# A change to a kernel

A Trainium2 kernel in raw Bass. Each change is traced through the code before it is run; then its result is given, and at the end why.

## The inputs

The reference program's inputs, by name, type and shape:

~~~text
x: float32 [8, 512, 512]
ctx_768: float32 [8, 77, 384]
L0_xattn_Wq: float32 [512, 512]
L0_xattn_Wk: float32 [384, 512]
L0_xattn_Wv: float32 [384, 512]
L0_xattn_Wo: float32 [512, 512]
L0_xattn_bo: float32 [512]
L0_ffn_clip_x: float32 [1]
L0_ffn_clip_down: float32 [1]
L0_ffn_w_gate: float32 [1408, 512]
L0_ffn_w_up: float32 [1408, 512]
L0_ffn_w_down: float32 [512, 1408]
~~~

## The kernel

This version passes the check below. Parts that the changes do not touch are left out, as marked.

~~~python
import concourse.bass as bass
from concourse import mybir
from contextlib import ExitStack
class Chain:
    def __init__(self, nc, ctx):
        self.nc, self.ctx = nc, ctx
        self.sems, self.count = {}, {}
        self.queue = {k: [] for k in ("pe", "act", "dve", "pool", "sp")}
        self.seen = {k: {} for k in self.queue}
    def add(self, engine, fn, waits=(), sig=None, by=1):
        need = []
        for tok in waits:
            if tok is None:
                continue
            name, value = tok
            if self.seen[engine].get(name, 0) < value:
                self.seen[engine][name] = value
                need.append((self.sems[name], value))
        sem = None
        if sig is not None:
            if sig not in self.sems:
                self.sems[sig] = self.ctx.enter_context(self.nc.semaphore(sig))
                self.count[sig] = 0
            sem = self.sems[sig]
            self.count[sig] += by
        self.queue[engine].append((need, fn, sem, by))
        return (sig, self.count[sig]) if sig is not None else None
    def dma(self, engine, out, in_, waits, sig):
        f32, f32r = mybir.dt.float32, mybir.dt.float32r
        out, in_ = (v.bitcast(f32) if v.dtype == f32r else v for v in (out, in_))
        return self.add(engine, lambda e: e.dma_start(out, in_), waits, sig, 16)
    def run(self, engine, e):
        for need, fn, sem, by in self.queue[engine]:
            for s, v in need:
                e.wait_ge(s, v)
            ins = fn(e)
            if sem is not None:
                ins.then_inc(sem, by)
class Tokens(dict):
    def get(self, key):
        return None if isinstance(key, int) and key < 0 else self[key]
def block_kernel(nc, x, xT, ctxT, Wq, Wk, Wv, Wo, bo, clip_x, clip_h, w_gate, w_up, w_down, out):
    f32, f32r, bf16 = mybir.dt.float32, mybir.dt.float32r, mybir.dt.bfloat16
    ALU, ACT, AX = mybir.AluOpType, mybir.ActivationFunctionType, mybir.AxisListType
    NB, L, H, D, I = 8, 77, 8, 512, 1408
    NT, NI = 32, 11
    HL = H * L
    MAGIC = 12582912.0
    EPS = 1e-5
    DEPTH = 6
    ctx = ExitStack()
    with ctx:
        c = Chain(nc, ctx)
        add, dma = c.add, c.dma
        def sb(stack, name, shape, dt=f32):
            return stack.enter_context(nc.sbuf_tensor(name, shape, dt))
        def dram(name, shape, dt):
            return nc.dram_tensor(name, shape, dt, kind="Internal").ap()
        vd = dram("v_halves", (NB * L, 2, D), f32)
# ... lines 60 to 87 left out
        sm8 = sb(ctx, "sm8", [128, 2, H])
        rs8 = sb(ctx, "rs8", [128, 2, H])
        clips = sb(ctx, "clips", [1, 2])
        sge = sb(ctx, "sge", [1, 2])
# ... lines 92 to 100 left out
        xTr = sb(early, "xTr", [128, 4, 512])
        xTs = sb(early, "xTs", [128, 2, 4, 512], f32r)
        XR = 9
        xn = sb(early, "xn", [128, XR, D])
        wos = sb(early, "wos", [128, 2, 4, D], f32r)
        kst = sb(early, "kst", [128, NB, 4, 2 * L])
        setup = ExitStack()
        wkr = sb(setup, "wkr", [128, 3, D])
        ctr = sb(setup, "ctr", [128, 3, NB * L])
        wqr = sb(setup, "wqr", [128, 4, D])
        wks = sb(setup, "wks", [128, 2, 3, D], f32r)
        cts = sb(setup, "cts", [128, 2, 3, NB * L], f32r)
        wvs = sb(setup, "wvs", [128, 2, 3, D], f32r)
        vst = sb(setup, "vst", [128, 2, 2, D], f32r)
        wor = sb(setup, "wor", [128, 4, D])
        wvr = sb(setup, "wvr", [128, 3, D])
        setup.close()
        late = ExitStack()
        UR = 3
        P = sb(late, "P", [128, UR, 640])
        qs = sb(late, "qs", [128, 2, 4, 512])
        RR = 3
        wint = sb(late, "wint", [128, I], bf16)
        wstg = sb(late, "wstg", [128, 2, NI, 128], bf16)
        os_ = sb(late, "os", [128, 2, 4, 512], f32r)
        x1 = sb(late, "x1", [128, RR, D])
        n2 = sb(late, "n2", [128, RR, D])
        vbd = sb(late, "vbd", [128, 2, 8, 128], f32r)
        pts = sb(late, "pts", [128, 2, 5, 512], f32r)
        wraw = sb(late, "wraw", [128, 2, I])
        late.close()
        early.close()
        tail = ExitStack()
        wgu = sb(tail, "wgu", [128, 4 * 2 * I], bf16)
        n2b = sb(tail, "n2b", [128, 2, 4, D])
        qb = sb(tail, "qb", [128, 4, D], bf16)
        nT = sb(tail, "nT", [128, 2, 4, 512], bf16)
        SR = 3
        sil = sb(tail, "sil", [128, SR, 512])
        wd = sb(tail, "wd", [128, NI, D], bf16)
        h = sb(tail, "h", [128, DEPTH, NI, 512])
        tail.close()
        QO = ctx.enter_context(nc.psum_tensor("QO", [128, 1024], f32))
        SP = ctx.enter_context(nc.psum_tensor("SP", [128, 1024], f32))
        PTP = ctx.enter_context(nc.psum_tensor("PTP", [128, 1024], f32))
        WOP = ctx.enter_context(nc.psum_tensor("WOP", [128, 512], f32))
        MI = ctx.enter_context(nc.psum_tensor("MI", [128, 512], f32))
        state = {"use": 0, "banks": [QO[:, 0:512], QO[:, 512:1024], PTP[:, 0:512], PTP[:, 512:1024]],
                 "free": [()] * 4}
        def three(ps, pairs):
            def fn(e):
                n = len(pairs)
                for i, (lh, ll, rh, rl) in enumerate(pairs):
                    e.matmul(ps, lh, rh, start=(i == 0), stop=False)
                    e.matmul(ps, lh, rl, start=False, stop=False)
                    m = e.matmul(ps, ll, rh, start=False, stop=(i == n - 1))
                return m
            return fn
        def qo_bank(pairs_of, width, rows, waits):
            at = state["use"] % len(state["banks"])
            state["use"] += 1
            bank = state["banks"][at][0:rows, 0:width]
            return at, bank, add("pe", three(bank, pairs_of), [*state["free"][at], *waits], "qo_mm")
        def qo_product(pairs_of, width, rows, waits, outs, out_waits):
            at, bank, t = qo_bank(pairs_of, width, rows, waits)
            for k, (view, hi, lo) in enumerate(outs(bank)):
                th = add("act", lambda e, a=hi, b=view: e.activation(a, b, ACT.Copy), [t, *out_waits],
                         "qo_hi")
                tl = add("dve", lambda e, a=lo, b=view, h_=hi: e.tensor_tensor(
                    a, b, h_.bitcast(f32), ALU.subtract), [th, *out_waits], "qo_lo")
                last = (th, tl)
            state["free"][at] = (last[1],)
            return last
        def copy(engine, dst, src, waits, sig):
            if engine == "act":
                return add("act", lambda e: e.activation(dst, src, ACT.Copy), waits, sig)
            return add(engine, lambda e: e.tensor_copy(dst, src), waits, sig)
        def less(engine, dst, a, b, waits, sig):
            return add(engine, lambda e: e.tensor_tensor(dst, a, b.bitcast(f32), ALU.subtract), waits, sig)
        t_wq = dma("sp", wqr[:, :, :], Wq.rearrange("(k p) n -> p k n", p=128), [], "ld_wq")
        t_ctx = dma("sp", ctr[:, :, :], ctxT.rearrange("(k p) n -> p k n", p=128), [], "ld_ctx")
        t_wk = dma("sp", wkr[:, :, :], Wk.rearrange("(k p) n -> p k n", p=128), [], "ld_wk")
        xT_v = xT.rearrange("(k p) n -> p k n", p=128)
        def load_xT(b, waits):
            return dma("sp", xTr[:, :, :], xT_v[:, :, b * 512:(b + 1) * 512], waits, "ld_xT")
        t_xT = {0: load_xT(0, [])}
        t_wv = dma("sp", wvr[:, :, :], Wv.rearrange("(k p) n -> p k n", p=128), [], "ld_wv")
        x_v = x.rearrange("(t p) d -> t p d", p=128)
        t_xn = Tokens()
        def load_xn(n, waits):
            t_xn[n] = dma("sp", xn[:, n % XR, :], x_v[n], waits, f"ld_xn{n % XR}")
        load_xn(0, [])
        t_wo = dma("sp", wor[:, :, :], Wo.rearrange("(k p) n -> p k n", p=128), [], "ld_wo")
# ... lines 194 to 209 left out
        def colsum(e):
            for k in range(4):
                m = e.matmul(WOP[:, :], ones[:, :], wqr[:, k, :], start=(k == 0), stop=(k == 3))
            return m
# ... lines 214 to 220 left out
        def k_part(half, j):
            s = slice(half * 308, half * 308 + 308)
            w = slice(j * 128, j * 128 + 128)
            b4 = slice(4 * half, 4 * half + 4)
            pairs = [(wks[:, 0, k, w], wks[:, 1, k, w], cts[:, 0, k, s], cts[:, 1, k, s])
                     for k in range(3)]
            at, bank, t = qo_bank(pairs, 308, 128, [t_ctxl, t_wkl])
            state["free"][at] = tuple(
                copy(engine, kst[64 * g:64 * g + 64, b4, j, L * g:L * g + L],
                     bank[64 * g:64 * g + 64, :].rearrange("p (b l) -> p b l", b=4), [t, t_kz], "K_" + engine)
                for g, engine in enumerate(("act", "dve")))
            return state["free"][at]
        t_wql, t_xTs = [], {0: []}
        def split_first_xT(k0):
            for k, eng in ((k0, "dve"), (k0 + 1, "pool")):
                t = copy("act", xTs[:, 0, k, :], xTr[:, k, :], [t_xT[0]], "xT_hi")
                t = less(eng, xTs[:, 1, k, :], xTr[:, k, :], xTs[:, 0, k, :], [t], "xT_lo_" + eng)
                t_xTs[0] = t_xTs[0][-1:] + [t]
        split_first_xT(0)
        for m in range(8):
            if m < 4:
                t = add("dve", lambda e, k=m: e.scalar_tensor_tensor(
                    out=wqr[:, k, :], in0=WOP[:, :], scalar=-1.0 / D, in1=wqr[:, k, :],
                    op0=ALU.mult, op1=ALU.add), [t_cs], "wq_c")
            t_kl = k_part(m // 4, m % 4)
            if m < 4:
                t = copy("act", wqs[:, 0, m, :], wqr[:, m, :], [t], "sp_hi")
                t_wql = [less("pool", wqs[:, 1, m, :], wqr[:, m, :], wqs[:, 0, m, :], [t], "wq_lo")]
            elif m == 4:
                split_first_xT(2)
                t_xT[1] = load_xT(1, t_xTs[0])
        t_c = ("wq_c", 4)
        state["banks"] = state["banks"][0:2]
        t_v = Tokens()
        def v_rows(r):
            m = min(128, NB * L - r * 128)
            w = slice(r * 128, r * 128 + m)
            pairs = [(cts[:, 0, k, w], cts[:, 1, k, w], wvs[:, 0, k, :], wvs[:, 1, k, :])
                     for k in range(3)]
            last = qo_product(pairs, 512, m, [t_wvl, t_ctxl], lambda bank: [
                (bank, vst[0:m, r % 2, 0, :], vst[0:m, r % 2, 1, :])], [t_v.get(r - 2)])
            t_v[r] = dma("sp", vd[r * 128:r * 128 + m], vst[0:m, r % 2], list(last), f"st_v{r % 2}")
        t_qh, t_S, t_sub, t_PT, t_PV, t_pl, t_Wo = [Tokens() for _ in range(7)]
        t_vb, t_exp, t_norm, t_r8, t_xb, t_x1, t_x1s, t_n2, t_n2s, t_am, t_mv2, t_r2 = [
            Tokens() for _ in range(12)]
        t_ph = Tokens()
        t_bn1, t_q, t_oss, t_st2, t_wmx, t_wsc = [Tokens() for _ in range(6)]
        def q_chunk(b, m):
            w = slice(m * 128, m * 128 + 128)
            pairs = [(wqs[:, 0, k, w], wqs[:, 1, k, w], xTs[:, 0, k, :], xTs[:, 1, k, :])
                     for k in range(4)]
            at, bank, t_qh[b, m] = qo_bank(pairs, 512, 128, [*t_wql, *t_xTs[b]])
            t_q[b] = copy("act", qs[:, b % 2, m, :], bank,
                          [t_qh[b, m], t_S.get(4 * (b - 2) + 3), t_ctxl, *t_wql], "q_out")
            state["free"][at] = (t_q[b],)
        BLOCKS = [(0, 0), (1, 0), (1, 1), (2, 1), (2, 2), (3, 2), (3, 3), (4, 3)]
        def load_vb(b):
            at = 0
            while at < HL:
                hh, l0, ch, p0 = at // L, at % L, at // 128, at % 128
                n = min(L - l0, 128 - p0)
                blk = BLOCKS.index((ch, hh // 2))
                t = dma("sp", vbd[p0:p0 + n, :, blk, (hh % 2) * 64:(hh % 2) * 64 + 64],
                        vd[b * L + l0:b * L + l0 + n, :, hh * 64:hh * 64 + 64],
                        [t_v[(b * L + L - 1) // 128], t_v[b * L // 128], t_PV.get(b - 1), t_vb["zero"]], "ld_vb")
                at += n
            t_vb[b] = t
        def S(n):
            b, t = n // 4, n % 4
            w = slice(t * 128, t * 128 + 128)
            def fn(e):
                for j in range(4):
                    o = SP[:, (j // 2) * 512 + (j % 2) * 154:(j // 2) * 512 + (j % 2) * 154 + 154]
                    m = e.matmul(o, qs[:, b % 2, j, w], kst[:, b, j, :], start=(j % 2 == 0), stop=True,
                                 skip_group_check=True)
                return m
            t_S[n] = add("pe", fn, [t_q[b], *t_kl, t_sub.get(n - 1)], "S_mm")
        S4 = SP[:, :].rearrange("p (a c) -> p a c", a=2)[:, :, 0:308].rearrange(
            "p a (h l) -> p a h l", h=4)
        t_mx, t_ag1, t_sum, t_rec = [Tokens() for _ in range(4)]
        def soft_max(n):
            mx = mx8[:, n % 2, :].rearrange("p (a h) -> p a h", a=2)
            t_mx[n] = add("dve", lambda e: e.reduce_max(mx, S4, AX.X), [t_S[n], t_sub.get(n - 2)],
                          "sm_max")
        def soft_sub(n):
            u = P[:, n % UR, 0:HL].rearrange("p (a h l) -> p a h l", a=2, h=4)
            mb = mx8[:, n % 2, :].rearrange("p (a h) -> p a h", a=2).unsqueeze(3).broadcast_to(
                [128, 2, 4, L])
            t_sub[n] = add("dve", lambda e: e.tensor_tensor(u, S4, mb, ALU.subtract),
                           [t_mx[n], t_PT.get(n - UR), t_wkl, t_ctxl], "sm_sub")
        def soft_exp(n):
            t_exp[n] = add("act", lambda e: e.activation(P[:, n % UR, 0:HL], P[:, n % UR, 0:HL], ACT.Exp,
                                                         scale=r8[:, n:n + 1]),
                           [t_sub[n], t_r8[n]], "sm_exp")
        def soft_sum(n):
            u = P[:, n % UR, 0:HL].rearrange("p (h l) -> p h l", h=H)
            t_sum[n] = add("dve", lambda e: e.reduce_sum(sm8[:, n % 2, :], u, AX.X), [t_exp[n]], "sm_sum")
        def soft_rec(n):
            t_rec[n] = add("dve", lambda e: e.reciprocal(rs8[:, n % 2, :], sm8[:, n % 2, :]),
                           [t_sum[n], t_norm.get(n - 2)], "sm_rec")
        def soft_norm(n):
            u = P[:, n % UR, 0:HL].rearrange("p (h l) -> p h l", h=H)
            rb = rs8[:, n % 2, :].unsqueeze(2).broadcast_to([128, H, L])
            t_norm[n] = add("pool", lambda e: e.tensor_tensor(u, u, rb, ALU.mult), [t_rec[n]], "sm_nrm")
        def PT(n):
            b, t = n // 4, n % 4
            def fn(e):
                for k in range(5):
                    m = e.transpose(PTP[:, k * 128:k * 128 + 128], P[:, n % UR, k * 128:k * 128 + 128],
                                    identF[:, :])
                return m
            t_PT[n] = add("pe", fn, [t_norm[n], t_pl.get(n - 1), t_pz, t_idF, *t_kl], "PT")
        PT_src = PTP[:, 0:640].rearrange("p (k c) -> p k c", k=5)
        def PT_high(n):
            b, t = n // 4, n % 4
            w = slice(t * 128, t * 128 + 128)
            t_ph[n] = copy("act", pts[:, 0, :, w], PT_src, [t_PT[n], t_PV.get(b - 1), t_wol, t_wvl], "PT_hi")
        def PT_low(n):
            w = slice(n % 4 * 128, n % 4 * 128 + 128)
            t_pl[n] = less("dve", pts[:, 1, :, w], PT_src, pts[:, 0, :, w], [t_ph[n]], "PT_lo")
        def PV(b, j):
            pairs = [(vbd[:, 0, i, :], vbd[:, 1, i, :], pts[:, 0, ch, :], pts[:, 1, ch, :])
                     for i, (ch, jj) in enumerate(BLOCKS) if jj == j]
            last = qo_product(pairs, 512, 128, [t_pl[4 * b + 3], t_vb[b]], lambda bank: [
                (bank, os_[:, 0, j, :], os_[:, 1, j, :])], [t_Wo.get(4 * b - 1)] + t_flat)
            t_oss[b, j] = last[1]
            t_PV[b] = ("qo_mm", c.count["qo_mm"])
        def wo_bank(n):
            return {28: SP[:, 0:512], 29: SP[:, 512:1024], 31: PTP[:, 0:512]}.get(n, WOP[:, :])
        def wo(n):
            b, t = n // 4, n % 4
            w = slice(t * 128, t * 128 + 128)
            free = t_x1.get(n - 1) if n < 28 else (t_sub[31], None, t_x1[27], t_pl[31])[n - 28]
            for j in range(4):
                def fn(e, j=j):
                    e.matmul(wo_bank(n), os_[:, 0, j, w], wos[:, 0, j, :], start=(j == 0), stop=False)
                    e.matmul(wo_bank(n), os_[:, 0, j, w], wos[:, 1, j, :], start=False, stop=False)
                    return e.matmul(wo_bank(n), os_[:, 1, j, w], wos[:, 0, j, :], start=False,
                                    stop=(j == 3))
                t_Wo[n] = add("pe", fn, [t_oss[b, j], t_wol, free, t_c], "Wo_mm")
        def first_stats(n):
            t_bn1[n] = add("dve", lambda e: e.bn_stats(out=bn1[:, n % 2, :], in_=xn[:, n % XR, :]),
                           [t_xn[n]], "st1")
        def first_aggr(n):
            t_ag1[n] = add("dve", lambda e: e.bn_aggr(out=mv1[:, n, :], in_=bn1[:, n % 2, :]),
                           [t_bn1[n]], "ag1")
        def first_scale(n):
            t1 = add("pool", lambda e: e.tensor_scalar(va[:, n:n + 1], mv1[:, n, 1:2], EPS, 64.0,
                                                       ALU.add, ALU.mult), [t_ag1[n]], "va")
            t_r8[n] = add("pool", lambda e: e.tensor_tensor(r8[:, n:n + 1], va[:, n:n + 1], mhalf[:, :],
                                                            ALU.pow), [t1, t_mh], "r8")
        def first_bias(n):
            t_xb[n] = add("pool", lambda e: e.tensor_tensor(xn[:, n % XR, :], xn[:, n % XR, :],
                                                            bob[:, :], ALU.add), [t_bn1[n], t_bo], "xb")
        def residual(n):
            k = n % RR
            t_x1[n] = add("dve", lambda e: e.tensor_tensor(x1[:, k, :], wo_bank(n), xn[:, n % XR, :],
                                                           ALU.add),
                          [t_Wo[n], t_xb[n], t_x1s.get(n - RR), t_n2.get(n - RR)] + t_flat, "x1")
            t_x1s[n] = dma("sp", x1d[n], x1[:, k, :], [t_x1[n]], f"st_x1_{k}")
        def second_stats(n):
            t_st2[n] = add("dve", lambda e: e.bn_stats(out=bn2[:, n % 2, :], in_=x1[:, n % RR, :]),
                           [t_x1[n]], "st2")
        def second_aggr(n):
            t_mv2[n] = add("dve", lambda e: e.bn_aggr(out=mv2[:, n, :], in_=bn2[:, n % 2, :]), [t_st2[n]],
                           "ag2")
        def second_scale(n):
            t1 = add("pool", lambda e: e.tensor_scalar(vb[:, n:n + 1], mv2[:, n, 1:2], EPS, 1.0,
                                                       ALU.add, ALU.mult), [t_mv2[n]], "vb")
            t2 = add("pool", lambda e: e.tensor_tensor(r2[:, n:n + 1], vb[:, n:n + 1], mhalf[:, :],
                                                       ALU.pow), [t1, t_mh], "r2")
            t_r2[n] = add("pool", lambda e: e.tensor_scalar(mr2[:, n:n + 1], mv2[:, n, 0:1],
                                                            r2[:, n:n + 1], -1.0, ALU.mult, ALU.mult),
                          [t2], "mr2")
        def normed(n):
            k = n % RR
            t_n2[n] = add("act", lambda e: e.activation(n2[:, k, :], x1[:, k, :], ACT.Identity,
                                                        bias=mr2[:, n:n + 1], scale=r2[:, n:n + 1]),
                          [t_r2[n], t_n2s.get(n - RR), t_am.get(n - RR)], "n2")
            t_n2s[n] = dma("sp", n2d[n], n2[:, k, :], [t_n2[n]], f"st_n2_{k}")
        def largest(n):
            t_am[n] = add("dve", lambda e: e.tensor_reduce(amx[:, n:n + 1], n2[:, n % RR, :], AX.X,
                                                           ALU.max, apply_absolute_value=True),
                          [t_n2[n]], "amx")
        t_xhs = {}
        def split_hi(b, k):
            t_xhs[b, k] = copy("act", xTs[:, 0, k, :], xTr[:, k, :], [t_xT[b], t_qh[b - 1, 3]], "xT_hi")
        def split_lo(b, k, engine="pool"):
            t = less(engine, xTs[:, 1, k, :], xTr[:, k, :], xTs[:, 0, k, :], [t_xhs[b, k]],
                     "xT_lo_" + engine)
            t_xTs[b] = [u for u in (t_xTs[b] if b in t_xTs else []) if u[0] != t[0]] + [t]
# ... lines 412 to 414 left out
        t_wr, t_wy, t_wb, t_wt, t_we, t_ws, t_wiv = [Tokens() for _ in range(7)]
        t_we["last"] = None
        W_ORDER = [*range(22)]
        for at, tile in ((4, 22), (8, 23), (12, 24), (16, 25)):
            W_ORDER.insert(at, tile)
        def w_row(i):
            i = W_ORDER[i]
            return (wg_v[i], 4) if i < 11 else (wu_v[i - 11], 4) if i < 22 else (wd_v[i - 22], NI)
        def w_load(i):
            src, n = w_row(i)
            t_wr[i] = dma("sp", wraw[:, i % 2, 0:n * 128], src, [t_wb.get(i - 2)],
                          f"ld_w{i % 2}")
        def w_top(i):
            v = wraw[:, i % 2, 0:w_row(i)[1] * 128]
            t_wmx[i] = add("dve", lambda e: e.tensor_reduce(wmx[:, i:i + 1], v, AX.X, ALU.max,
                                                            apply_absolute_value=True), [t_wr[i]], "w_mx")
        def w_scale(i):
            at = W_ORDER[i]
            t_wsc[i] = add("dve", lambda e: e.tensor_scalar_mul(wsc[:, at:at + 1], wmx[:, i:i + 1],
                                                                1.0 / 127.0), [t_wmx[i]], "w_sc")
        def w_inverse(i):
            t_wiv[i] = add("dve", lambda e: e.reciprocal(
                wiv[:, i:i + 1], wsc[:, W_ORDER[i]:W_ORDER[i] + 1]), [t_wsc[i]],
                           "w_iv")
        def w_round(i):
            n = w_row(i)[1]
            v = wraw[:, i % 2, 0:n * 128]
            t_wy[i] = add("act", lambda e: e.activation(v, v, ACT.Identity, bias=magic[:, :],
                                                        scale=wiv[:, i:i + 1]), [t_wiv[i], t_mg], "w_y")
        def w_integer(i):
            n = w_row(i)[1]
            v = wraw[:, i % 2, 0:n * 128]
            t_wb[i] = add("pool", lambda e: e.tensor_scalar(wint[:, 0:n * 128], v, -MAGIC, 1.0, ALU.add,
                                                            ALU.mult), [t_wy[i], t_wt.get(i - 1)], "w_int")
        MIb = MI[:, :].bitcast(bf16)
        PTb = PTP[:, :].bitcast(bf16)
        def w_turn(i, n):
            nb = w_row(i)[1]
            dst = [(MIb if k < 8 else PTb)[:, (k if k < 8 else k + 2) * 128:][:, 0:128] for k in range(nb)]
            def fn(e):
                for k in range(nb):
                    m = e.transpose(dst[k], wint[:, k * 128:k * 128 + 128], identB[:, :])
                return m
            t_wt[i] = add("pe", fn, [t_wb[i], t_idB, t_we.get("last")] + ([t_pl[n - 1]] if nb > 8 else []),
                          "w_tr")
        def w_out(i, n, part):
            nb = w_row(i)[1]
            src, k0, k1, t = ((MIb[:, 0:1024], 0, min(nb, 8), None),
                              (PTb[:, 1280:1664], 8, nb, t_PT.get(n) if nb > 8 else None))[part]
            t_we["last"] = add("act", lambda e: e.activation(
                wstg[:, i % 2, k0:k1, :], src[:, 0:(k1 - k0) * 128].rearrange("p (k c) -> p k c", c=128),
                ACT.Copy), [t_wt[i], t, t_ws.get(i - 2)], "w_ev")
            if part == 1:
                return
            at = W_ORDER[i]
            out_ = wgud[:, :, at * 128:at * 128 + 128] if at < 22 else wdd[:, :, (at - 22) * 128:(at - 21) * 128]
            t_ws[i] = dma("sp", out_, wstg[:, i % 2, 0:nb, :], [t_we["last"]], f"st_w{i % 2}")
        for k in range(3):
            t = copy("act", wvs[:, 0, k, :], wvr[:, k, :], [t_wv], "wv_hi")
            t_wvl = less("dve", wvs[:, 1, k, :], wvr[:, k, :], wvs[:, 0, k, :], [t], "wv_lo")
        first_stats(0)
        first_aggr(0)
        first_scale(0)
        t_woh = copy("act", wos[:, 0], wor[:, :, :], [t_wo], "wo_hi")
        t_wol = None
        for m in range(4):
            q_chunk(0, m)
            if m in (1, 2):
                first_stats(m)
                first_aggr(m)
                first_scale(m)
        t_wol = less("pool", wos[:, 1], wor[:, :, :], wos[:, 0], [t_woh], "wo_lo")
        t_pz = add("pool", lambda e: e.memset(P[:, :, HL:640], 0.0), [t_ctxl, t_wkl], "c_pz")
        v_rows(0)
        S(0)
        soft_max(0)
        soft_sub(0)
        soft_exp(0)
        soft_sum(0)
        soft_rec(0)
        soft_norm(0)
        v_rows(1)
        S(1)
        soft_max(1)
        soft_sub(1)
        for k in range(4):
            split_hi(1, k)
            split_lo(1, k, ("dve", "pool")[k % 2])
        v_rows(2)
        soft_exp(1)
        for n in range(4, XR):
            load_xn(n, [])
        t_sge = add("act", lambda e: e.activation(sge[:, :], clips[:, :], ACT.Exp, scale=-1.0),
                    [t_clip], "sg_e")
        t_sg = add("dve", lambda e: e.tensor_scalar_add(sgp[:, :], sge[:, :], 1.0), [t_sge], "sg_p")
        t_sg = add("dve", lambda e: e.reciprocal(sg[:, :], sgp[:, :]), [t_sg], "sg")
        DEFER = (1, 2)
        def attend(s):
            b, t = s // 4, s % 4
            on = {"s": s + 1 < NT, "x": s + 3 < NT, "wo": s >= 5, "n2": s >= 6, "am": s >= 7, "w": 1 <= s < 27,
                  "turn": 2 <= s < 28, "pv": t == 0 and b >= 1}
            big = on["turn"] and w_row(s - 2)[1] > 8
            def when(key, fn, *args):
                if on[key]:
                    fn(*args)
            def x_in():
                if s + 4 >= XR and s + 4 < NT:
                    load_xn(s + 4, [t_x1.get(s + 4 - XR)])
            def turned():
                if big:
                    w_turn(s - 2, s)
                PT(s)
                if big:
                    w_out(s - 2, s, 1)
                PT_high(s)
                if big:
                    w_out(s - 2, s, 0)
            if s < 26 and s != 2:
                w_load(s)
            if t == 0 and b + 2 < NB:
                t_xT[b + 2] = load_xT(b + 2, t_xTs[b + 1])
            late_low = s - 1 >= 0 and (s - 1) % 4 in DEFER
            if t == 0:
                when("x", first_stats, s + 3)
                when("w", w_top, s - 1)
                when("x", first_aggr, s + 3)
                when("w", w_scale, s - 1)
                when("x", first_scale, s + 3)
                when("wo", wo, s - 5)
                when("wo", residual, s - 5)
                x_in()
                when("w", w_inverse, s - 1)
                when("pv", PV, b - 1, 0)
                when("wo", second_stats, s - 5)
                when("wo", second_aggr, s - 5)
                when("wo", second_scale, s - 5)
                when("pv", PV, b - 1, 1)
                if s > 0:
                    S(s + 1)
                    soft_max(s + 1)
                    soft_sub(s + 1)
                when("pv", PV, b - 1, 2)
                if s > 0:
                    soft_exp(s + 1)
                if big:
                    w_turn(s - 2, s)
                PT(s)
                when("am", largest, s - 7)
                when("s", soft_sum, s + 1)
                when("s", soft_rec, s + 1)
                when("pv", PV, b - 1, 3)
                if 1 <= b < NB:
                    load_vb(b)
                if big:
                    w_out(s - 2, s, 1)
                PT_high(s)
                if big:
                    w_out(s - 2, s, 0)
                if t not in DEFER:
                    PT_low(s)
                when("w", w_round, s - 1)
            elif t < 3:
                when("s", S, s + 1)
                if s == 1:
                    v_rows(4)
                when("s", soft_max, s + 1)
                if late_low:
                    PT_low(s - 1)
                if s >= 29:
                    wo(s - 5)
                    residual(s - 5)
                when("s", soft_sub, s + 1)
                when("s", soft_exp, s + 1)
                if s >= 29:
                    second_stats(s - 5)
                when("am", largest, s - 7)
                when("w", w_top, s - 1)
                when("s", soft_sum, s + 1)
                when("w", w_scale, s - 1)
                when("s", soft_rec, s + 1)
                when("w", w_inverse, s - 1)
                if b + 1 < NB:
# ... lines 597 to 677 left out
            if more:
                for k in range(2 if s == 2 else 3):
                    split_lo(b + 2, k)
                when("w", w_integer, s - 1)
            else:
                when("w", w_integer, s - 1)
                if t != 0:
                    when("wo", second_scale, s - 5)
                    when("x", first_scale, s + 3)
                if s == 1:
                    t_vb["zero"] = add("pool", lambda e: e.memset(vbd[:, :, :, :].bitcast(f32), 0.0),
                                       [t_v[4], t_v[3], t_wol], "c_vz")
                when("x", first_bias, s + 3)
            if more:
                when("wo", second_scale, s - 5)
                when("x", first_scale, s + 3)
                when("x", first_bias, s + 3)
            if t == 3 and 1 <= b and b + 2 < NB:
                q_chunk(b + 2, 0)
            if s == 0:
                q_chunk(1, 0)
            if s == 1:
                w_load(2)
        t_nl = {}
        def load_n2(b, waits):
            for tt in range(4):
                t_nl[b, tt] = dma("sp", n2b[:, b % 2, tt, :], n2d[4 * b + tt], waits, f"ld_n2b{b % 2}{tt}")
        t_dgs = []
        def spread_scale():
            def fn(e):
                for r in range(4):
                    m = e.matmul(MI[:, r * 128:r * 128 + 128], ones[:, :],
                                 wraw[:, 0, r * 128:r * 128 + 128], start=True, stop=True)
                return m
            t = add("pe", fn, [*t_dgs, t_we["last"]], "sd_mm")
            t_dgs.append(copy("dve", sdb[:, :], MI[:, :], [t], "sdb"))
        for s in range(32):
            attend(s)
            if s == 1:
                t_flat = [t_v[4], t_v[3], t_wol, ("qo_mm", c.count["qo_mm"])]
                load_vb(0)
            if s == 28:
                for r in range(4):
                    dgt = wraw[:, 0, r * 128:r * 128 + 128]
                    t = add("dve", lambda e, r=r, dgt=dgt: e.tensor_scalar_mul(
                        dgt, identF[:, :], wsc[:, 22 + r:23 + r]),
                        [t_idF, t_wsc[25], t_wb[24], t_wb[25]], "dg")
                t_dgs.append(t)
            if s == 31:
                gone = [t_S[31], t_q[7], t_ws[24], t_ws[25]]
                t_wgu = dma("sp", wgu[:, :], wgud.rearrange("p k n -> p (k n)"), gone, "ld_wgu")
        t_sdb = t_dgs[-1]
        wo(27)
        normed(26)
        residual(27)
        second_stats(27)
        PV(7, 0)
        second_aggr(27)
        second_scale(27)
        PV(7, 1)
        PV(7, 2)
        largest(25)
        PV(7, 3)
        largest(26)
        for n in range(28, NT):
            wo(n)
            normed(n - 1)
            residual(n)
            second_stats(n)
            second_aggr(n)
            second_scale(n)
            if n > 28:
                largest(n - 2)
            if n == 30:
                load_n2(0, gone[:2] + [t_n2s[tt] for tt in range(4)])
# ... lines 753 to 755 left out
        load_n2(1, gone[:2] + [t_n2s[4 + tt] for tt in range(4)])
        add("act", lambda e: e.activation(warm[:, :], sge[:, :], ACT.Silu), [t_sge], "warm")
        def keep_clock(n):
            def fn(e):
                for _ in range(n):
                    m = e.matmul(WOP[:, 0:128], ones[:, :], ones[:, :], start=True, stop=True)
                return m
            add("pe", fn, [t_x1[30]])
        def whole_scale(which, src, waits):
            keep_clock(20 if which == 0 else 8)
            a = add("dve", lambda e: e.reduce_max(gcol[:, which:which + 1], src, AX.X), waits, "g_col")
            a = add("pe", lambda e: e.transpose(MI[0:1, 0:128], gcol[:, which:which + 1], identF[:, :]),
                    [a, t_sdb], "g_tr")
            keep_clock(4)
            a = add("dve", lambda e: e.reduce_max(gtop[:, which:which + 1], MI[0:1, 0:128], AX.X),
                    [a], "g_top")
            a = add("dve", lambda e: e.tensor_scalar(gsc[:, which, 0:1], gtop[:, which:which + 1],
                                                     sg[:, which:which + 1], 1.0 / 127.0, ALU.mult,
                                                     ALU.mult), [a, t_sg], "g_s")
            a = add("dve", lambda e: e.reciprocal(gsc[:, which, 1:2], gsc[:, which, 0:1]), [a], "g_s")
            a = add("pe", lambda e: e.matmul(MI[:, 256:258], ones[0:1, :], gsc[:, which, :],
                                             start=True, stop=True), [a], "g_mm")
            keep_clock(10)
            return copy("dve", g2[:, which, :], MI[:, 256:258], [a], "g_out")
# ... lines 780 to 782 left out
        PB = PTP[:, :].bitcast(bf16)
# ... lines 784 to 786 left out
        def quant_y(b, tt):
            v = n2b[:, b % 2, tt, :]
            if b == 0 and tt % 2 == 0:
                t_xy[4 * b + tt] = add("dve", lambda e: e.tensor_scalar(
                    v, v, g2[:, 0, 1:2], MAGIC, ALU.mult, ALU.add), [t_nl[b, tt], t_g1], "x_y0")
            else:
                t_xy[4 * b + tt] = add("act", lambda e: e.activation(
                    v, v, ACT.Identity, bias=magic[:, :], scale=g2[:, 0, 1:2]), [t_nl[b, tt], t_g1], "x_y")
        def quant_top(b, tt):
            n = 4 * b + tt
            t_q1[n] = add("dve", lambda e: e.tensor_scalar(qb[:, tt, :], n2b[:, b % 2, tt, :], -MAGIC,
                                                           127.0, ALU.add, ALU.min),
                          [t_xy[n], t_qt.get(n - 4)] + flown, "x_q")
        def quant_low(b, tt):
            n = 4 * b + tt
            t_qd[n] = add("dve", lambda e: e.tensor_scalar_max(qb[:, tt, :], qb[:, tt, :], -128.0),
                          [t_q1[n]], "x_q2")
        def turn(b, tt, engine="act"):
            n = 4 * b + tt
            def fn(e):
                for k in range(4):
                    m = e.transpose(PB[:, (n % 2) * 1024 + k * 128:(n % 2) * 1024 + k * 128 + 128],
                                    qb[:, tt, k * 128:k * 128 + 128], identB[:, :])
                return m
            t_qt[n] = add("pe", fn, [t_qd[n], t_nT.get(n - 2)], "x_tr")
            t_nT[n] = copy(engine, nT[:, b % 2, :, tt * 128:tt * 128 + 128],
                           PB[:, (n % 2) * 1024:(n % 2) * 1024 + 512].rearrange("p (k c) -> p k c", k=4),
                           [t_qt[n], t_u.get((b - 2) * NI + NI - 1)] + flown,
                           "x_T_" + engine)
        def ffn(b, ic):
# ... lines 817 to 820 left out
            def prod(ps, col):
                def fn(e):
                    for k in range(4):
                        m = e.matmul(ps, wv_[:, k, col:col + 128], nT[:, b % 2, k, :], start=(k == 0),
                                     stop=(k == 3))
                    return m
                return fn
# ... lines 828 to 875 left out
        def load_x1(m):
            n = 4 * order[m // 4] + m % 4
            t_xl1[m] = dma("sp", xo[:, m % 4, :], x1d[n],
                           [t_oa.get(m - 4), t_x1s[n], t_q1[31]], f"ld_x1b{m % 4}")
# ... lines 880 to 898 left out
        def finish_h():
            if halfway:
                i, p, qv, a = halfway.pop()
                done[i, p] = add("dve", lambda e: e.tensor_scalar_max(qv, qv, -128.0), [a], "h_q2")
        def load_h(i, p):
            k0, k1 = parts_of[NB - 1][p]
            t_back[i, p] = dma("sp", h[:, where[i], k0:k1, :].rearrange("p k n -> p (k n)"),
                               hd[i][:, k0 * 512:k1 * 512], [done[i, len(parts_of[i]) - 1], t_sp[i]],
                               f"ld_h{i}{p}")
        down_bank = [QO[:, 0:512], QO[:, 512:1024], SP[:, 0:512], SP[:, 512:1024], PTP[:, 0:512],
                     PTP[:, 512:1024], WOP[:, :], MI[:, :]]
        def down_part(i, tt, p):
            m = 4 * i + tt
            ps = down_bank[m % 8]
            k0, k1 = parts_of[i][p]
            def fn(e):
                for k in range(k0, k1):
                    mm = e.matmul(ps, hq[:, i % 2, k, tt * 128:tt * 128 + 128], wd[:, k, :],
                                  start=(k == 0), stop=(k == NI - 1))
                return mm
            t_dn[m] = add("pe", fn, [done[i, p], t_wdl, t_om.get(m - 8), t_g2], "dn_mm")
# ... lines 920 to 961 left out
        def _(e):
            c.run("sp", e)
        @block.gpsimd
        def _(e):
            c.run("pool", e)
        @block.scalar
        def _(e):
            c.run("act", e)
        @block.vector
        def _(e):
            c.run("dve", e)
        @block.tensor
        def _(e):
            c.run("pe", e)
def kernel(**inputs):
# ... lines 977 to 991 left out
    args = [nc.dram_tensor(k, a.shape, mb.dt.from_np(a.dtype), kind="ExternalInput").ap()
            for k, a in arrays.items()]
    args.append(nc.dram_tensor("out_0", (4096, 512), mb.dt.float32, kind="ExternalOutput").ap())
# ... lines 995 to 998 left out
~~~

## The check

Each version is built for the chip and then run in the instruction-level simulator with its race detector on. The run must end, and the outputs must be finite and agree with the reference within bounds. A version can fail by a data race, a semaphore race, a deadlock, NaN or inf, wrong values, a read of memory that it has not written, or a refusal by the build. The simulator fills memory that was never written with NaN and refuses most reads of bytes that still belong to an earlier tile.

## Change 1, to the kernel above

~~~diff
--- before.py
+++ after.py
@@ -117,7 +117,8 @@
         setup.close()
         late = ExitStack()
         UR = 3
-        P = sb(late, "P", [128, UR, 640])
+        P = sb(late, "P", [128, UR, HL])
+        PN = sb(late, "PN", [128, 2, 640])
         qs = sb(late, "qs", [128, 2, 4, 512])
         RR = 3
         wint = sb(late, "wint", [128, I], bf16)
@@ -125,7 +126,7 @@
         os_ = sb(late, "os", [128, 2, 4, 512], f32r)
         x1 = sb(late, "x1", [128, RR, D])
         n2 = sb(late, "n2", [128, RR, D])
-        vbd = sb(late, "vbd", [128, 2, 8, 128], f32r)
+        vbd = sb(late, "vbd", [128, 2, 5, 128], f32r)
         pts = sb(late, "pts", [128, 2, 5, 512], f32r)
         wraw = sb(late, "wraw", [128, 2, I])
         late.close()
@@ -265,6 +266,7 @@
             Tokens() for _ in range(12)]
         t_ph = Tokens()
         t_bn1, t_q, t_oss, t_st2, t_wmx, t_wsc = [Tokens() for _ in range(6)]
+        t_dgs = []
         def q_chunk(b, m):
             w = slice(m * 128, m * 128 + 128)
             pairs = [(wqs[:, 0, k, w], wqs[:, 1, k, w], xTs[:, 0, k, :], xTs[:, 1, k, :])
@@ -273,17 +275,15 @@
             t_q[b] = copy("act", qs[:, b % 2, m, :], bank,
                           [t_qh[b, m], t_S.get(4 * (b - 2) + 3), t_ctxl, *t_wql], "q_out")
             state["free"][at] = (t_q[b],)
-        BLOCKS = [(0, 0), (1, 0), (1, 1), (2, 1), (2, 2), (3, 2), (3, 3), (4, 3)]
+        M0 = 64
+        M1 = L - M0
         def load_vb(b):
-            at = 0
-            while at < HL:
-                hh, l0, ch, p0 = at // L, at % L, at // 128, at % 128
-                n = min(L - l0, 128 - p0)
-                blk = BLOCKS.index((ch, hh // 2))
-                t = dma("sp", vbd[p0:p0 + n, :, blk, (hh % 2) * 64:(hh % 2) * 64 + 64],
-                        vd[b * L + l0:b * L + l0 + n, :, hh * 64:hh * 64 + 64],
-                        [t_v[(b * L + L - 1) // 128], t_v[b * L // 128], t_PV.get(b - 1), t_vb["zero"]], "ld_vb")
-                at += n
+            waits = [t_v[(b * L + L - 1) // 128], t_v[b * L // 128], t_PV.get(b - 1), t_vb["zero"]]
+            for hh in range(H):
+                c0, j = hh % 2 * 64, hh // 2
+                for p0, blk, l0, l1 in ((c0, j, 0, M0), (16 * hh, 4, M0, L)):
+                    t = dma("sp", vbd[p0:p0 + l1 - l0, :, blk, c0:c0 + 64],
+                            vd[b * L + l0:b * L + l1, :, hh * 64:hh * 64 + 64], waits, "ld_vb")
             t_vb[b] = t
         def S(n):
             b, t = n // 4, n % 4
@@ -307,7 +307,7 @@
             mb = mx8[:, n % 2, :].rearrange("p (a h) -> p a h", a=2).unsqueeze(3).broadcast_to(
                 [128, 2, 4, L])
             t_sub[n] = add("dve", lambda e: e.tensor_tensor(u, S4, mb, ALU.subtract),
-                           [t_mx[n], t_PT.get(n - UR), t_wkl, t_ctxl], "sm_sub")
+                           [t_mx[n], t_norm.get(n - UR), t_wkl, t_ctxl], "sm_sub")
         def soft_exp(n):
             t_exp[n] = add("act", lambda e: e.activation(P[:, n % UR, 0:HL], P[:, n % UR, 0:HL], ACT.Exp,
                                                          scale=r8[:, n:n + 1]),
@@ -320,13 +320,16 @@
                            [t_sum[n], t_norm.get(n - 2)], "sm_rec")
         def soft_norm(n):
             u = P[:, n % UR, 0:HL].rearrange("p (h l) -> p h l", h=H)
-            rb = rs8[:, n % 2, :].unsqueeze(2).broadcast_to([128, H, L])
-            t_norm[n] = add("pool", lambda e: e.tensor_tensor(u, u, rb, ALU.mult), [t_rec[n]], "sm_nrm")
+            for at, l0, l1, pitch in ((0, 0, M0, 64), (512, M0, L, 16)):
+                to = PN[:, n % 2, at:at + H * pitch].rearrange("p (h l) -> p h l", h=H)[:, :, 0:l1 - l0]
+                rb = rs8[:, n % 2, :].unsqueeze(2).broadcast_to([128, H, l1 - l0])
+                t_norm[n] = add("pool", lambda e, to=to, rb=rb, l0=l0, l1=l1: e.tensor_tensor(
+                    to, u[:, :, l0:l1], rb, ALU.mult), [t_rec[n], t_PT.get(n - 2), t_pz], "sm_nrm")
         def PT(n):
             b, t = n // 4, n % 4
             def fn(e):
                 for k in range(5):
-                    m = e.transpose(PTP[:, k * 128:k * 128 + 128], P[:, n % UR, k * 128:k * 128 + 128],
+                    m = e.transpose(PTP[:, k * 128:k * 128 + 128], PN[:, n % 2, k * 128:k * 128 + 128],
                                     identF[:, :])
                 return m
             t_PT[n] = add("pe", fn, [t_norm[n], t_pl.get(n - 1), t_pz, t_idF, *t_kl], "PT")
@@ -338,26 +341,52 @@
         def PT_low(n):
             w = slice(n % 4 * 128, n % 4 * 128 + 128)
             t_pl[n] = less("dve", pts[:, 1, :, w], PT_src, pts[:, 0, :, w], [t_ph[n]], "PT_lo")
+        pv_at = {}
+        def PV_rest(b):
+            banks = []
+            for j in range(2):
+                at = state["use"] % 2
+                state["use"] += 1
+                banks.append((at, state["banks"][at], state["free"][at]))
+            banks.append((None, MI[:, :], (t_we["last"], *t_dgs[1:])))
+            banks.append((None, WOP[:, :], (t_x1.get(4 * b - 1),)))
+            pv_at[b] = banks
+            def fn(e):
+                for i, (hv, hp) in enumerate(((0, 0), (0, 1), (1, 0))):
+                    for j in range(4):
+                        q = slice(32 * j, 32 * j + 32)
+                        m = e.matmul(banks[j][1], vbd[q, hv, 4, :], pts[q, hp, 4, :], start=(i == 0), stop=False)
+                return m
+            add("pe", fn, [t_pl[4 * b + 3], t_vb[b], *(t for bank in banks for t in bank[2])], "qo_mm")
         def PV(b, j):
-            pairs = [(vbd[:, 0, i, :], vbd[:, 1, i, :], pts[:, 0, ch, :], pts[:, 1, ch, :])
-                     for i, (ch, jj) in enumerate(BLOCKS) if jj == j]
-            last = qo_product(pairs, 512, 128, [t_pl[4 * b + 3], t_vb[b]], lambda bank: [
-                (bank, os_[:, 0, j, :], os_[:, 1, j, :])], [t_Wo.get(4 * b - 1)] + t_flat)
-            t_oss[b, j] = last[1]
-            t_PV[b] = ("qo_mm", c.count["qo_mm"])
+            at, bank, _ = pv_at[b][j]
+            def fn(e):
+                e.matmul(bank, vbd[:, 0, j, :], pts[:, 0, j, :], start=False, stop=False)
+                e.matmul(bank, vbd[:, 0, j, :], pts[:, 1, j, :], start=False, stop=False)
+                return e.matmul(bank, vbd[:, 1, j, :], pts[:, 0, j, :], start=False, stop=True)
+            t_PV[b] = add("pe", fn, [], "qo_mm")
+            hi, lo = os_[:, 0, j, :], os_[:, 1, j, :]
+            waits = [t_Wo.get(4 * b - 1)] + t_flat
+            th = add("act", lambda e: e.activation(hi, bank, ACT.Copy), [t_PV[b], *waits], "qo_hi")
+            t_oss[b, j] = add("dve", lambda e: e.tensor_tensor(lo, bank, hi.bitcast(f32), ALU.subtract),
+                              [th, *waits], "qo_lo")
+            if j < 2:
+                state["free"][at] = (t_oss[b, j],)
+            elif j == 2:
+                t_we["last"] = t_oss[b, j]
         def wo_bank(n):
             return {28: SP[:, 0:512], 29: SP[:, 512:1024], 31: PTP[:, 0:512]}.get(n, WOP[:, :])
         def wo(n):
             b, t = n // 4, n % 4
             w = slice(t * 128, t * 128 + 128)
-            free = t_x1.get(n - 1) if n < 28 else (t_sub[31], None, t_x1[27], t_pl[31])[n - 28]
+            free = t_x1.get(n - 1) if n < 28 else (t_sub[31], None, t_oss[7, 3], t_pl[31])[n - 28]
             for j in range(4):
                 def fn(e, j=j):
                     e.matmul(wo_bank(n), os_[:, 0, j, w], wos[:, 0, j, :], start=(j == 0), stop=False)
                     e.matmul(wo_bank(n), os_[:, 0, j, w], wos[:, 1, j, :], start=False, stop=False)
                     return e.matmul(wo_bank(n), os_[:, 1, j, w], wos[:, 0, j, :], start=False,
                                     stop=(j == 3))
-                t_Wo[n] = add("pe", fn, [t_oss[b, j], t_wol, free, t_c], "Wo_mm")
+                t_Wo[n] = add("pe", fn, [t_oss[b, 3 if t == 0 else j], t_wol, free, t_c], "Wo_mm")
         def first_stats(n):
             t_bn1[n] = add("dve", lambda e: e.bn_stats(out=bn1[:, n % 2, :], in_=xn[:, n % XR, :]),
                            [t_xn[n]], "st1")
@@ -484,7 +513,7 @@
                 first_aggr(m)
                 first_scale(m)
         t_wol = less("pool", wos[:, 1], wor[:, :, :], wos[:, 0], [t_woh], "wo_lo")
-        t_pz = add("pool", lambda e: e.memset(P[:, :, HL:640], 0.0), [t_ctxl, t_wkl], "c_pz")
+        t_pz = add("pool", lambda e: e.memset(PN[:, :, 512:640], 0.0), [t_ctxl, t_wkl], "c_pz")
         v_rows(0)
         S(0)
         soft_max(0)
@@ -544,25 +573,26 @@
                 when("wo", residual, s - 5)
                 x_in()
                 when("w", w_inverse, s - 1)
+                if s > 0:
+                    S(s + 1)
+                    soft_max(s + 1)
+                    soft_sub(s + 1)
+                when("pv", PV_rest, b - 1)
                 when("pv", PV, b - 1, 0)
+                if s > 0:
+                    soft_exp(s + 1)
                 when("wo", second_stats, s - 5)
                 when("wo", second_aggr, s - 5)
                 when("wo", second_scale, s - 5)
                 when("pv", PV, b - 1, 1)
-                if s > 0:
-                    S(s + 1)
-                    soft_max(s + 1)
-                    soft_sub(s + 1)
                 when("pv", PV, b - 1, 2)
-                if s > 0:
-                    soft_exp(s + 1)
+                when("s", soft_sum, s + 1)
+                when("s", soft_rec, s + 1)
+                when("pv", PV, b - 1, 3)
                 if big:
                     w_turn(s - 2, s)
                 PT(s)
                 when("am", largest, s - 7)
-                when("s", soft_sum, s + 1)
-                when("s", soft_rec, s + 1)
-                when("pv", PV, b - 1, 3)
                 if 1 <= b < NB:
                     load_vb(b)
                 if big:
@@ -702,7 +732,6 @@
         def load_n2(b, waits):
             for tt in range(4):
                 t_nl[b, tt] = dma("sp", n2b[:, b % 2, tt, :], n2d[4 * b + tt], waits, f"ld_n2b{b % 2}{tt}")
-        t_dgs = []
         def spread_scale():
             def fn(e):
                 for r in range(4):
@@ -731,6 +760,7 @@
         normed(26)
         residual(27)
         second_stats(27)
+        PV_rest(7)
         PV(7, 0)
         second_aggr(27)
         second_scale(27)
~~~

### Trace

1. Hunks in order.
- `P` becomes [128,3,616]; new `PN` [128,2,640]; later tensors in `late` shift.
- `vbd` shrinks from 8 blocks to 5.
- `t_dgs` is created earlier, and its later creation goes.
- `load_vb`: 16 DMAs per b instead of 12, on `ld_vb`.
- `soft_sub` waits on `t_norm(n-UR)` instead of `t_PT`.
- `soft_norm` writes `PN` with two pool ops; `PT` reads `PN`.
- New `PV_rest`: 32-row products into two QO halves, MI and WOP. `PV` adds to them and rewrites `t_we["last"]`.
- `wo` waits change for n=30 and for t==0.
- `t_pz` clears `PN`. The t==0 order changes. `PV_rest(7)` enters the tail.

2. Layout of the product. `PN` holds head h, l<64, at 64h+l, and l=64..76 at 512+16h. Chunk j<4 therefore has head 2j on rows 0-63 and head 2j+1 on rows 64-127. `load_vb` uses `c0 = hh % 2 * 64` both as p0 and as column, so hh=3 lands in block 1, rows 64-127, columns 64-127. The tail of hh=3 goes to rows 48-60 of block 4; `PV_rest` j=1 reads rows 32-63, which hold heads 2 and 3. hh=7 reaches 112-124, inside 128. The indices agree, and all 77 rows of each head are covered once.

3. Are all bytes that `PT` reads written? Columns 0-511 come from the first pool op, 512+16h..+12 from the second, and the three pad columns per head from `memset(PN[:, :, 512:640])` over both slots. Both ops wait `t_pz`. In `vbd` the pad rows and off-diagonal halves are covered by the whole memset, and the loads wait `t_vb["zero"]`. No unwritten read is left.

4. Slot reuse. `PN[n%2]` is rewritten after `t_PT.get(n-2)`. The last reader of `P[n%3]` is now the second pool op of n, and `t_norm[n]` is its count, reached only after both increments. `soft_sub(3)` waits `t_norm[0]`, so it cannot overtake either. `rs8` reuse waits `t_norm(n-2)`, likewise the second count.

5. Aliasing with `setup`, bytes from its start. Setup: wkr 0-6144, ctr -13536, wqr -21728, wks -34016, cts -48800, wvs -61088, vst -69280, wor -77472, wvr -83616. New late: P 0-7392, PN -12512, qs -28896, wint -31712, wstg -37344, os -53728, x1 -59872, n2 -66016, vbd -71136, pts -91616, wraw -102880.
- PN lies in ctr; `t_pz` waits `t_ctxl`.
- qs lies over ctr, wqr and wks; `q_out` waits `t_ctxl`, `t_wql` and `t_qh`, a PE token after every `k_part`.

6. wstg now reaches cts 34016-37344, which it did not before. Can `w_out` overwrite cts while `v_rows` reads it? `w_out` waits `t_wt[0]`, a PE transpose issued at s=2, after `v_rows(4)` at s=1; the Trainium skill's TensorE page states that matmuls start and complete in program order. The reads are over by then. Other late tensors:
- wint stays inside wks, read by PE in `k_part`; its chain starts at `t_wr[0]`. The K products were waited for by DVE (bank evacuation, `K_dve`), and `w_top` on DVE feeds that chain, so the order is carried.
- os and x1 wait `t_flat`, which holds the last `qo_mm` and both vst stores.
- n2 now reaches well into vst; `normed` follows `x1` through st2, ag2, r2, so it inherits `t_flat`.
- vbd reaches wor to 71136; the memset waits `t_wol`, `t_v[3]`, `t_v[4]`.
- pts waits `t_wol` and `t_wvl`.

7. Space: the printed early (79104) plus late (102880) is 181984 bytes, against 203776 for tail from the same start. Growth in late is 1760 bytes, below the tail. The tail's `h` overlays late; the printed chain through `t_g1` follows PE's last reads and `t_sdb`, which follows `t_wb[25]` and the scale. The quantising step also waits `flown`, whose definition is left out.

8. Banks of `PV_rest`. It runs at s=4b for b-1. For s=4: QO halves wait their `free` tokens; MI waits `t_we["last"]`; WOP waits `t_x1[-1]`, which is None. WOP's earlier reader is the `wq_c` op: PE waited `t_wql` in `q_chunk`, whose chain passes `wq_c` 4, so it closes. At s=16, b-1=3: WOP waits `t_x1[11]`, issued just above by `residual(s - 5)` =11. In the tail, `residual(27)` precedes `PV_rest(7)`, giving `t_x1[27]`.

9. Who takes the banks next? `wo(4b)` at t==0 waits `t_oss[b,3]` before writing WOP; `wo(30)` does too. MI: `PV(b,2)` stores `t_oss[b,2]` in `t_we["last"]`, which the next `w_turn` or `spread_scale` waits on. For b=7, `t_dgs[1:]` adds the `sdb` read. `g_tr` on MI follows `wo(28)`, which waited `t_oss[7,3]`, a later `qo_lo` count than [7,2]. The `w_turn`/`w_out` pair for small tiles is in left-out lines; its placement at t==0 cannot be checked. Big tiles are i=4,8,12,16, at s=6,10,14,18, never t==0. No `q_chunk` stands between `PV_rest` and `PV(...,3)`, so the two QO halves stay held.

10. Accumulation. In each bank, `PV_rest` opens with start at i==0, adds twice, then `PV` adds three with start=False. Could another start clear the bits? Four groups sit in four banks, and the PSUM page confines the clearing to one bank. Could different row tiles write one bank together? Quadrant j writes only bank j. The following 128-row matmul comes after it in PE order; the Trainium skill does not say how a 32-row then a full tile meet in one bank, though matmuls complete in issue order. Operands start at 0/32/64/96 with equal row ranges for both, which the skill lists as legal tile positions. hh·hp, hh·lp, lh·hp are the same three terms as before.

11. Deadlock at s=4b. PE: wo, S(s+1), PV_rest, PV0-3, PT(s). ACT: hi0, exp(s+1), hi1, hi2, hi3. DVE: residual, max, sub(s+1), lo0, stats, lo1, lo2, sum, rec, lo3. S needs `t_sub[s]` from the earlier pass; PV_rest needs `t_pl[s-1]`, t=3, not deferred. sub needs `t_norm[s-2]`; exp needs sub, which precedes lo0; sum needs exp, which precedes hi1. rec needs `t_norm[s-1]`, which needs PT(s-3). PT(s) needs `t_norm[s]`, waiting PT(s-2). Every edge points backwards, so no cycle. At s=0 `soft_sum(1)` uses `soft_exp(1)` from before the loop.

12. `ld_vb` is shared by 16 DMAs, but `t_vb[b]` is the count of all, and the next load waits `t_PV(b-1)`, after PE consumed that count. No partial count is waited on.

13. Weighing: nothing printed fails. The riskiest new access is `PV_rest` writing MI and WOP, closed by `t_we["last"]`, `t_x1.get(4 * b - 1)` and `t_oss[b, 3 if t == 0 else j]`. Residual doubt lies with mixed tile heights in one accumulation and with the left-out `w_turn` calls. The forecast is a pass.

Verdict before the run: it passes the check (chance of passing: 83 in 100).

### Result

The version passed the check. It also gave the right result on a Trainium2 chip.

## Why change 1 passed

A near version failed with a data race:

~~~text
RaceCondition: Single-core race (core 0)
WRITE(pts) without proper synchronization with prior op READ(vst) that updates st_v1 to 16, but this WRITE only waited on st_v1 >= 0. The prior op is SDMA packets on HWDGE queue of SP (qSPDynamicHW) engines 0,1,2,3,4,5,6,7,8,9,10,11,12,13,14,15 (#13 on engine 0).
Prior Instruction I-71 :  SP DMACopy wait:S[qo_lo]>=2 out=[dt.float32@v_halves_set+131072:[[1024, 128], [1, 1024]]] in=[dt.float32@vst_set+1024:[[2048, 128], [1, 1024]]] queue=qSPDynamicHW mode=Copy oob_is_err=True cce_op=AluOpType.bypass single_packet=False ant_dge_precooked=True  update:S[st_v1]+=16
[cut]
~~~

From that version to this one:

~~~diff
--- before.py
+++ after.py
@@ -117,7 +117,7 @@
         setup.close()
         late = ExitStack()
-        UR = 2
+        UR = 3
         P = sb(late, "P", [128, UR, HL])
-        PN = sb(late, "PN", [128, UR, 640])
+        PN = sb(late, "PN", [128, 2, 640])
         qs = sb(late, "qs", [128, 2, 4, 512])
         RR = 3
@@ -322,13 +322,13 @@
             u = P[:, n % UR, 0:HL].rearrange("p (h l) -> p h l", h=H)
             for at, l0, l1, pitch in ((0, 0, M0, 64), (512, M0, L, 16)):
-                to = PN[:, n % UR, at:at + H * pitch].rearrange("p (h l) -> p h l", h=H)[:, :, 0:l1 - l0]
+                to = PN[:, n % 2, at:at + H * pitch].rearrange("p (h l) -> p h l", h=H)[:, :, 0:l1 - l0]
                 rb = rs8[:, n % 2, :].unsqueeze(2).broadcast_to([128, H, l1 - l0])
                 t_norm[n] = add("pool", lambda e, to=to, rb=rb, l0=l0, l1=l1: e.tensor_tensor(
-                    to, u[:, :, l0:l1], rb, ALU.mult), [t_rec[n], t_PT.get(n - UR), t_pz], "sm_nrm")
+                    to, u[:, :, l0:l1], rb, ALU.mult), [t_rec[n], t_PT.get(n - 2), t_pz], "sm_nrm")
         def PT(n):
             b, t = n // 4, n % 4
             def fn(e):
                 for k in range(5):
-                    m = e.transpose(PTP[:, k * 128:k * 128 + 128], PN[:, n % UR, k * 128:k * 128 + 128],
+                    m = e.transpose(PTP[:, k * 128:k * 128 + 128], PN[:, n % 2, k * 128:k * 128 + 128],
                                     identF[:, :])
                 return m
~~~

The tightest place is the overlay of `late` on `setup`. `PT_high` writes `pts` after `t_wol` and `t_wvl` but names no `t_v` token, so `pts` must lie clear of `vst`, which the `st_v0`/`st_v1` stores read. What keeps it clear is `UR = 3` in the size of `P`. With `P` at 7392 bytes, `pts` starts at 71136 from the common start, 1856 bytes past the end of `vst` at 69280.

In the near version `UR = 2` makes `P` 2464 bytes smaller, so `pts` starts at 68672 and its first 608 bytes fall on the end of `vst`. The message fits: I-71 reads `vst_set+1024` and writes `v_halves_set+131072`, which is row 128, so it is the store of `v_rows(1)`. The `pts` write waited only on `st_v1 >= 0`. The writer's id is cut; likely it is `PT_high(0)`, whose first 512 bytes lie inside the overlap. The `PN` edits in both hunks leave two slots and the wait at n-2, as before.

The original kernel also had `pts` clear, at 69376, because `vbd` had eight blocks. `vbd` still overlaps `vst`, but its memset waits `t_v[4], t_v[3]`. The rule, that an overlapping write by a compute engine must wait for the earlier DMA read, comes from the message; the offsets come from the code.

The trace in hindsight. Steps 5 and 6 decided it: their byte table puts `vst` at 61088-69280 and `pts` at 71136-91616, and the recount agrees. They never say that `pts` lacks a wait on the `vst` stores and that only this 1856-byte gap protects it; step 13 names `PV_rest` as the riskiest access instead. Step 9's placement of small `w_turn` calls and step 7's `flown` rested on left-out lines. The passing check found no fault in either, and the right chip result answers for this kernel step 10's doubt about a 32-row tile followed by a full tile in one bank.

To carry over. When a buffer in an overlaid region changes size, recompute the byte range of every later buffer and match each new overlap to a wait on the old tensor's last reader, its outgoing DMAs included.
